# A change to a kernel

A Trainium2 kernel in raw Bass. Each change is traced through the code before it is run; then its result is given, and at the end why.

## The inputs

From the reference program:

~~~python
kernel_name = 'mk_seq_postln_d1_jaxref_r4_5eac0b'
~~~

The reference program's inputs, by name, type and shape:

~~~text
L0_attn_x: float32 [8, 1024, 256]
L0_attn_wq: float32 [256, 256]
L0_attn_wk: float32 [256, 256]
L0_attn_wv: float32 [256, 256]
L0_attn_wo: float32 [256, 256]
L0_ffn_k0: bool [512, 1024]
L0_ffn_k1: bool [1024, 1024]
L0_ffn_k2: bool [1024, 256]
L0_ffn_s0: float32 []
L0_ffn_s1: float32 []
L0_ffn_s2: float32 []
~~~

## The kernel

This version passes the check below. Parts that the changes do not touch are left out, as marked.

~~~python
from contextlib import ExitStack
import concourse.bass as bass
from concourse import mybir
import numpy as np
F32, BF16, F16, U8 = mybir.dt.float32, mybir.dt.bfloat16, mybir.dt.float16, mybir.dt.uint8
ALU, ACT, AX = mybir.AluOpType, mybir.ActivationFunctionType, mybir.AxisListType
P = 128
B, S, D = 8, 1024, 256
H, HD = 16, 16
T = S // P
F = 1024
HG = 4
G = H // HG
NC = D // P
BANK = 512
EPS = 1e-5
LOWEST = -3.0e38
SCALE = float(HD) ** -0.5
Q_PARTS = (0, 1, 2, 0, 1, 0)
K_PARTS = (0, 0, 0, 1, 1, 2)
KR = HD * len(Q_PARTS)
KM = KR + 3
W1_SCALE = 1.0 / 16
OUT_FACTOR = 2.0 * 2.0 * 2.0 / W1_SCALE
def spread(n, i, of):
    return n * (i + 1) // of - n * i // of
ST_UNITS = (
    ((0, 0, 512, 0),),
# ... lines 29 to 37 left out
NU = len(ST_UNITS)
DIAG = tuple(tuple(c for k, a, b, c in u if a == k * P) for u in ST_UNITS)
MASKED = tuple(u for u in range(NU) if DIAG[u])
MX_UNITS = (
# ... lines 42 to 50 left out
)
NMX = len(MX_UNITS)
TURN_LATER = 2
MX_ORDER = []
for g in range(G):
    for n in range(HG * NMX):
        MX_ORDER.append((g, n // NMX, n % NMX))
        if g > 0 and n == TURN_LATER - 1:
            MX_ORDER.append((g - 1, None, None))
MX_ORDER.append((G - 1, None, None))
MXB = len(MX_ORDER)
TURN_AT = [MX_ORDER.index((g, None, None)) for g in range(G)]
ROPE_BESIDE = (3, 3, 3, 3, 2, 0, 0, 0)
MX_BESIDE = ((0, 0, 0, 0, 0, 4, 4, 4, 2, 2, 2, 2), (5, 5, 5, 5, 5, 5, 5, 5, 2, 2, 2, 1))
MX_MLP = sum(map(sum, MX_BESIDE))
MX_FIRST = TURN_AT[0] + 1
OT_UNIT, XT_UNIT = 3, 6
def shares(total, weights):
    sums = [sum(weights[:i]) for i in range(len(weights) + 1)]
    return tuple(total * b // sums[-1] - total * a // sums[-1] for a, b in zip(sums, sums[1:]))
MX_AT = shares(MXB - 1 - MX_MLP, (1, 2, 3, 3, 4, 4, 4, 4, 4) + (4, 4, 4, 1, 4, 4, 1, 4, 4)
               + (4, 4, 4, 1, 4, 4, 1, 0, 0)) + (0,) * NU
MX_AT_FIRST = (shares(TURN_AT[1] + 1 - MX_FIRST, (4, 4, 4, 4, 4, 4, 4))
               + shares(MXB - 1 - TURN_AT[1] - 1, (4, 4) + (4, 4, 4, 1, 4, 4, 1, 4, 4) + (4, 4, 4, 1, 4, 4, 1))
               + (0,) * (2 + NU))
assert len(MX_AT) == len(MX_AT_FIRST) == G * NU
STACK_OF = (0, 1, 2, 0)
V_ROW = HD + 1
LAG = 2
RING = 3
def take(steps, n):
    if steps is not None:
        for _ in range(n):
            next(steps, None)
def first(b):
    return isinstance(b, int) and b == 0
def build(nc, x, wq, wk, wv, wo, k0, k1, k2, s0, s1, s2, cos, sin, ident, tri, out, scratch):
    with ExitStack() as ctx:
        def sb(name, shape, dt):
            return ctx.enter_context(nc.sbuf_tensor(name, shape, dt))
        def sem(name):
            return ctx.enter_context(nc.semaphore(name))
        psum = ctx.enter_context(nc.psum_tensor("psum", [P, 8, BANK], F32))
# ... lines 94 to 115 left out
        v_ones = v_all[:, :, 0:H * V_ROW].rearrange("p t (h d) -> p t h d", d=V_ROW)
        parts = sb("parts", [P, 2, 3, S], BF16)
        q_st = sb("q_st", [P, 3, HG, S], BF16)
        k_st = sb("k_st", [P, 3, HG, S], BF16)
        rope_buf = sb("rope_buf", [P, 3, S], F32)
        swapped, turned, rest = rope_buf[:, 0, :], rope_buf[:, 1, :], rope_buf[:, 2, :]
# ... lines 122 to 162 left out
        turned_done = sem("turned_done")
        hi_done, rest_done, mid_done = sem("hi_done"), sem("rest_done"), sem("mid_done")
        parts_done = sem("parts_done")
        stored = [sem("stored0"), sem("stored1")]
# ... lines 167 to 192 left out
        NMASK = len(MASKED)
        def stacked_value(b, g):
            return b * 384 + 192 * (1 + (g == 3)) if STACK_OF[g] == 0 else b * 192 + 192
        block = ctx.enter_context(nc.Block())
        @block.sync
        def _(sp):
# ... lines 199 to 213 left out
            def store_parts(b, n):
                sp.wait_ge(parts_done, b * 4 + n + 1)
                sp.sem_inc(sp_passed, 1)
                sp.dma_start(scratch[n // 2, n % 2].rearrange("r p n -> p r n"), parts[:, n % 2, :, :])\
                    .then_inc(stored[n % 2], 16)
            def stack(b, g):
                c, row, buf = g // 2, (g % 2) * HG * HD, STACK_OF[g]
                if row == 0:
                    for qk in range(2):
                        sp.wait_ge(stored[qk], b * 32 + 16 * c + 16)
                        sp.sem_inc(sp_passed, 1)
                if g == 3:
# ... lines 226 to 234 left out
            def max_rows(b, g):
                sp.wait_ge(m_split, b * 4 + g + 1)
                sp.sem_inc(sp_passed, 1)
                for r in range(3):
                    sp.dma_start(q_st[KR + r:KR + r + 1, STACK_OF[g], :, :].rearrange("p j (t n) -> p (j t) n", n=P),
                                 m_parts[:, r, :]).then_inc(m_rows, 16)
            def load_x(nxt):
                sp.wait_ge(x_kept, nxt)
                sp.sem_inc(sp_passed, 1)
                sp.wait_ge(xt_mm, nxt * 2)
                sp.sem_inc(sp_passed, 1)
                sp.dma_start(x_in[:, :, :], x[nxt].rearrange("(t p) d -> p t d", p=P)).then_inc(x_loaded, 16)
            def store_out(f, c):
                sp.wait_ge(out_done, f * 8 + 4 * (c + 1))
                sp.sem_inc(sp_passed, 1)
                sp.dma_start(out[f, c * BANK:(c + 1) * BANK, :].rearrange("(t p) d -> p t d", p=P), y[:, :, :])\
                    .then_inc(out_stored, 16)
            def one(b, f, last=False):
                stack(b, 0)
                stack(b, 1)
                store_parts(b, 2)
                store_parts(b, 3)
                stack(b, 2)
                if not last:
                    load_x(b + 1)
                if f is not None:
                    store_out(f, 0)
                max_rows(b, 0)
                if f is not None:
                    store_out(f, 1)
                max_rows(b, 1)
                stack(b, 3)
                max_rows(b, 2)
                max_rows(b, 3)
                if not last:
                    store_parts(b + 1, 0)
                    store_parts(b + 1, 1)
# ... lines 272 to 281 left out
        def _(pe):
            def turn(dst, src):
                return pe.matmul(dst, src, id_sb[:, :], start=True, stop=True, is_transpose=True,
                                 skip_group_check=True)
            def turn_x(b, h):
                if h == 0:
                    pe.wait_ge(x_loaded, b * 16 + 16)
                elif first(b):
                    pe.wait_ge(xt_copied, 1)
                for c in range(NC):
                    for t in range(4):
                        mm = turn(psum[:, 4 + c, t * P:(t + 1) * P], x_in[:, 4 * h + t, c * P:(c + 1) * P])
                mm.then_inc(xt_mm, 1)
            def project_v(b, h):
                if h:
                    pe.wait_ge(v_copied, b * 2 + 1)
                elif first(b):
                    pe.wait_ge(xt_copied, 2)
                else:
                    pe.wait_ge(exp_done, b * 72 - 1)
                for t in range(4 * h, 4 * h + 4):
                    for c in range(NC):
                        mm = pe.matmul(psum[:, t // 2 - 2 * h, (t % 2) * D:(t % 2 + 1) * D],
                                       x_t[:, c, t * P:(t + 1) * P], w_qkv[:, c, 0, :],
                                       start=(c == 0), stop=(c == NC - 1), skip_group_check=True)
                mm.then_inc(v_mm, 1)
            def project_qk(b, n, h):
                bank = 6 if n == 3 else 4
                if h == 0:
                    if n == 0:
                        pe.wait_ge(xt_copied, b * 2 + 2)
                        if not first(b):
                            pe.wait_ge(mx_read, b * MXB)
                    elif n == 1:
                        pe.wait_ge(cos_done, b * 4 + 1)
                        if not first(b):
                            pe.wait_ge(normed, b * 4 - 1)
                    elif first(b):
                        pe.wait_ge(cos_done, 2)
                    else:
                        pe.wait_ge(res_done, b * T - (4 if n == 2 else 0))
                for c in range(NC):
                    mm = pe.matmul(psum[:, bank + h, :],
                                   w_qkv[:, c, 1 + n % 2, (n // 2) * P:(n // 2 + 1) * P],
                                   x_t[:, c, h * BANK:(h + 1) * BANK],
                                   start=(c == 0), stop=(c == NC - 1), skip_group_check=True)
                if h:
                    mm.then_inc(qk_mm, 1)
            def turn_x1(f, h):
                if h == 0:
                    pe.wait_ge(at_copied, f * 2 + 2)
                pe.wait_ge(x1_done, f * T + 4 * h + 4)
                for c in range(NC):
                    for t in range(4):
                        mm = turn(psum[:, 2 * h + c, t * P:(t + 1) * P], x1[:, 4 * h + t, c * P:(c + 1) * P])
                mm.then_inc(x1t_mm, 1)
            def mlp(f, k, steps=None):
                n = 0
                def bank():
                    nonlocal n
                    if n < 4:
                        if k == 0:
                            pe.wait_ge(x1_lo_done, f * 2 + 1 + n // 2)
                        else:
                            pe.wait_ge(y_done, f * 8 + n + 1)
                    elif n < 20:
                        pe.wait_ge(h_lo, f * 32 + 16 * k + n - 3)
                    n += 1
                    return (n - 1) % 4
                for o in range(F // P):
                    q = bank()
                    for c in range(NC):
                        for a in (x1_hi, x1_lo):
                            mm = pe.matmul(psum[:, q, :], w0[:, c, o * P:(o + 1) * P],
                                           a[:, c, k * BANK:(k + 1) * BANK],
                                           start=(c == 0 and a is x1_hi), stop=(c == NC - 1 and a is x1_lo),
                                           skip_group_check=True)
                    mm.then_inc(ff_mm, 1)
                for o in range(F // P):
                    q = bank()
                    for c in range(F // P):
                        if o == 0:
                            pe.wait_ge(h_lo, f * 32 + 16 * k + c + 1)
                        for i, a in enumerate(h1):
                            mm = pe.matmul(psum[:, q, :], w1[:, c, o * P:(o + 1) * P], a[:, c, :],
                                           start=(c == 0 and i == 0), stop=(c == 7 and i == 1),
                                           skip_group_check=True)
                        if c == 7:
                            mm.then_inc(ff_mm, 1)
                        take(steps, spread(MX_BESIDE[k][o], c, 8))
                for t in range(4):
                    q = bank()
                    for c in range(F // P):
                        if t == 0:
                            pe.wait_ge(h_lo, f * 32 + 16 * k + 8 + c + 1)
                        for i, a in enumerate(h2):
                            mm = pe.matmul(psum[:, q, 0:D], a[:, c, t * P:(t + 1) * P], w2[:, c, :],
                                           start=(c == 0 and i == 0), stop=(c == 7 and i == 1),
                                           skip_group_check=True)
                        if c == 7:
                            mm.then_inc(ff_mm, 1)
                        take(steps, spread(MX_BESIDE[k][8 + t], c, 8))
            def maxima(b):
                for e, (g, j, u) in enumerate(MX_ORDER):
                    buf = STACK_OF[g]
                    if j == u == 0:
                        pe.wait_ge(stacked[buf], stacked_value(b, g))
                    if j is None:
                        pe.wait_ge(mx_read, b * MXB + e - 1)
                        pe.wait_ge(m_found, b * 4 + g + 1)
                        turn(psum[:, 4 + e % 2, 0:P], m_col[:, :]).then_inc(mx_mm, 1)
                        yield
                        continue
                    if e == 0:
                        pe.wait_ge(cos_done, b * 4 + 3)
                    elif e >= 2:
                        pe.wait_ge(mx_read, b * MXB + e - 1)
                    for t, a, end, col in MX_UNITS[u]:
                        mm = pe.matmul(psum[:, 4 + e % 2, col:col + end - a],
                                       q_st[0:KR, buf, j, t * P:(t + 1) * P], k_st[0:KR, buf, j, a:end],
                                       start=True, stop=True, skip_group_check=True)
                    mm.then_inc(mx_mm, 1)
                    yield
            def scores_t(b, f, g, u, h):
                if u == 0 and h == 0:
                    pe.wait_ge(m_rows, b * 192 + 48 * (g + 1))
                if g > 0 or u > 0:
                    pe.wait_ge(exp_done, b * 72 + 18 * g + 2 * u + h - 1)
                elif f is not None:
                    pe.wait_ge(y_done, f * 8 + 6 + 2 * h)
                else:
                    pe.wait_ge(v_copied, 2)
                for i in range(2):
                    for t, a, e, col in ST_UNITS[u]:
                        mm = pe.matmul(psum[:, 2 * h + i, col:col + e - a],
                                       k_st[0:KM, STACK_OF[g], 2 * h + i, t * P:(t + 1) * P],
                                       q_st[0:KM, STACK_OF[g], 2 * h + i, a:e],
                                       start=True, stop=True, skip_group_check=True)
                mm.then_inc(st_mm, 1)
            def times_v(b, g, u):
                if g == 0 and u == 0:
                    pe.wait_ge(cos_done, b * 4 + 4)
                elif g > 0 and u < 2:
                    pe.wait_ge(o_copied, b * 8 + 2 * g - 1 + u)
                pe.wait_ge(exp_done, b * 72 + 18 * g + 2 * u + 2)
                if u in MASKED:
                    pe.wait_ge(mask_done, b * 4 * NMASK + NMASK * g + MASKED.index(u) + 1)
                for t, a, e, col in ST_UNITS[u]:
                    bank, first = a // BANK, a - a // BANK * BANK
                    for j in range(HG):
                        mm = pe.matmul(psum[32 * j:32 * j + 32, 6 + bank, first:first + e - a],
                                       v_all[:, t, (HG * g + j) * V_ROW:(HG * g + j) * V_ROW + 32],
                                       probs[:, (NU * g + u) % RING, j, col:col + e - a],
                                       start=(t == 0), stop=(u == NU - 1 or (bank == 0 and u == 4)),
                                       skip_group_check=True)
                mm.then_inc(pv_done, 1)
            def turn_o(b, g):
                pe.wait_ge(o_copied, b * 8 + 2 * g + 2)
                q = 4 if g < G - 1 else 2
                for t in range(T):
                    mm = turn(psum[:, q + t // 4, (t % 4) * P:(t % 4 + 1) * P], o_t[:, t * P:(t + 1) * P])
                mm.then_inc(ot_mm, 1)
            def attention(b, f, steps, last):
                taken = MX_MLP if f is not None else MX_FIRST
                for g in range(G):
                    for u in range(NU):
                        n = (MX_AT if f is not None else MX_AT_FIRST)[NU * g + u]
                        ot = u == OT_UNIT and g > 0
                        xt = u == XT_UNIT and g in (1, 2) and not last
                        if g == G - 1 and u == 0 and not last:
                            project_qk(b + 1, 0, 0)
                            project_qk(b + 1, 0, 1)
                        scores_t(b, f, g, u, 0)
                        if u == OT_UNIT + 1 and 0 < g < G - 1:
                            pe.wait_ge(normed, b * 4 + g)
                        if u == XT_UNIT + 1 and g in (1, 2) and not last:
                            pe.wait_ge(xt_copied, (b + 1) * 2 + g)
                        if ot or xt:
                            take(steps, n)
                            taken += n
                            pe.wait_ge(mx_read, b * MXB + taken)
                            if g == G - 1 and not last:
                                pe.wait_ge(cos_done, (b + 1) * 4 + 1)
                            if ot:
                                turn_o(b, g - 1)
                            else:
                                turn_x(b + 1, g - 1)
                            n = 0
                        else:
                            take(steps, spread(n, 0, 3))
                        scores_t(b, f, g, u, 1)
                        take(steps, spread(n, 1, 3))
                        if u >= LAG:
                            times_v(b, g, u - LAG)
                        elif g > 0:
                            times_v(b, g - 1, NU - LAG + u)
                        take(steps, spread(n, 2, 3))
                        if not ot and not xt:
                            taken += n
                        if g == G - 2 and u == XT_UNIT + 1:
                            take(steps, 1)
                            taken += 1
                        if g == G - 1 and u in (4, 5) and not last:
                            project_qk(b + 1, 1, u - 4)
                assert taken == MXB
                for u in range(NU - LAG, NU):
                    times_v(b, G - 1, u)
            def out_project(b, f, last):
                if not last:
                    project_v(b + 1, 0)
                pe.wait_ge(exp_done, b * 72 + 72)
                turn_o(b, G - 1)
                if not last:
                    project_v(b + 1, 1)
                pe.wait_ge(normed, b * 4 + 4)
                for h in range(2):
                    if h == 1 and not last:
                        pe.wait_ge(v_copied, (b + 1) * 2 + 2)
                    for c in range(NC):
                        for t in range(4):
                            mm = turn(psum[:, 2 - 2 * h + c, t * P:(t + 1) * P],
                                      attn[:, 4 * h + t, c * P:(c + 1) * P])
                    mm.then_inc(at_mm, 1)
                if not last:
                    pe.wait_ge(cos_done, (b + 1) * 4 + 2)
                pe.wait_ge(mx_read, b * MXB + MXB)
                pe.wait_ge(o_copied, b * 8 + 8)
                for t in range(T):
                    if t % 4 == 0:
                        pe.wait_ge(at_copied, b * 2 + t // 4 + 1)
                    for c in range(NC):
                        mm = pe.matmul(psum[:, 4 + t // 2, (t % 2) * D:(t % 2 + 1) * D],
                                       attn_t[:, c, t * P:(t + 1) * P], w_o[:, c, :],
                                       start=(c == 0), stop=(c == NC - 1), skip_group_check=True)
                    mm.then_inc(wo_mm, 1)
            def one(b, f, last=False):
                steps = maxima(b)
                project_qk(b, 2, 0)
                project_qk(b, 2, 1)
                project_qk(b, 3, 0)
                if f is not None:
                    turn_x1(f, 0)
                    project_qk(b, 3, 1)
                    turn_x1(f, 1)
                    mlp(f, 0, steps)
                    mlp(f, 1, steps)
                else:
                    project_qk(b, 3, 1)
                    take(steps, MX_FIRST)
                attention(b, f, steps, last)
                out_project(b, f, last)
            pe.wait_ge(id_in, 16)
# ... lines 534 to 548 left out
            turn_x1(B - 1, 1)
            mlp(B - 1, 0)
            mlp(B - 1, 1)
        @block.scalar
        def _(act):
            def copy_xt(b, h):
                act.wait_ge(xt_mm, b * 2 + h + 1)
                act.activation(x_t[:, :, h * BANK:(h + 1) * BANK], psum[:, 4:6, :], ACT.Copy).then_inc(xt_copied, 1)
            def copy_v(b, h):
                act.wait_ge(v_mm, b * 2 + h + 1)
                act.activation(v_ones[:, 4 * h:4 * h + 4, :, 0:HD],
                               psum[:, 0:2, :].rearrange("p b (t h d) -> p (b t) h d", t=2, d=HD),
                               ACT.Copy).then_inc(v_copied, 1)
            def turn_x1(f):
                for h in range(2):
                    act.wait_ge(x1t_mm, f * 2 + h + 1)
                    act.activation(x1_hi[:, :, h * BANK:(h + 1) * BANK], psum[:, 2 * h:2 * h + 2, :], ACT.Copy)\
                        .then_inc(x1_hi_done, 1)
            def mlp(f, k):
                for n in range(16):
                    act.wait_ge(ff_mm, f * 40 + 20 * k + n + 1)
                    h = (h1 if n < 8 else h2)[0]
                    act.activation(h[:, n % 8, :], psum[:, n % 4, :], ACT.Relu).then_inc(h_hi, 1)
            def exps(b, g, u, h):
                act.wait_ge(st_mm, b * 72 + 18 * g + 2 * u + h + 1)
                U = NU * g + u
                if U >= RING and h == 0:
                    act.wait_ge(pv_done, b * 36 + U - RING + 1)
                act.activation(probs[:, U % RING, 2 * h:2 * h + 2, :], psum[:, 2 * h:2 * h + 2, :], ACT.Exp,
                               scale=SCALE).then_inc(exp_done, 1)
            def copy_o(b, g, h):
                act.wait_ge(pv_done, b * 36 + NU * g + (5 if h == 0 else NU))
                if g > 0:
                    act.wait_ge(ot_mm, b * 4 + g)
                act.activation(o_t[:, h * BANK:(h + 1) * BANK], psum[:, 6 + h, :], ACT.Copy).then_inc(o_copied, 1)
            def attention(b, last):
                for g in range(G):
                    for u in range(NU):
                        if u == LAG and g > 0:
                            copy_o(b, g - 1, 1)
                        exps(b, g, u, 0)
                        if u == XT_UNIT and g in (1, 2) and not last:
                            copy_xt(b + 1, g - 1)
                        exps(b, g, u, 1)
                        if u == NU - 1:
                            copy_o(b, g, 0)
                copy_o(b, G - 1, 1)
                if not last:
                    copy_v(b + 1, 0)
                    copy_v(b + 1, 1)
                for h in range(2):
                    act.wait_ge(at_mm, b * 2 + h + 1)
                    act.activation(attn_t[:, :, h * BANK:(h + 1) * BANK], psum[:, 2 - 2 * h:4 - 2 * h, :], ACT.Copy)\
                        .then_inc(at_copied, 1)
            def one(b, f, last=False):
                if f is not None:
                    turn_x1(f)
                    mlp(f, 0)
                    mlp(f, 1)
                attention(b, last)
            for h in range(2):
                copy_xt(0, h)
            act.wait_ge(pool_ready, 1)
            for h in range(2):
                copy_v(0, h)
            act.wait_ge(setup_step, 8)
            act.activation(w1[:, :, :], k1_u8, ACT.Identity, scale=w1_scale[:, 0:1], bias=w1_bias[:, 0:1])\
                .then_inc(weights_ready, 1)
            act.activation(w2[:, :, :], k2_u8, ACT.Identity, scale=2.0, bias=minus_one[:, 0:1])\
                .then_inc(weights_ready, 1)
            act.activation(w0[:, :, :], w0_diff, ACT.Copy, scale=s_sign[:, 0:1]).then_inc(weights_ready, 1)
            act.wait_ge(weights_ready, 3)
            one(0, None)
            with act.Fori(0, B - 2) as i:
                one(i + 1, i)
            one(B - 1, B - 2, last=True)
            turn_x1(B - 1)
            mlp(B - 1, 0)
            mlp(B - 1, 1)
        @block.gpsimd
        def _(pool):
            pool.memset(v_all[:, :, :], 1.0).then_inc(pool_ready, 1)
            def keep_x(b):
                pool.wait_ge(x_loaded, b * 16 + 16)
                if not first(b):
                    pool.wait_ge(res_done, b * T)
                pool.sem_inc(pool_passed, 1)
                pool.tensor_copy(x_res[:, :, :], x_in[:, :, :]).then_inc(x_kept, 1)
            def times_sin(b, n):
                pool.wait_ge(swap_done, b * 4 + n + 1)
                if n or not first(b):
                    pool.wait_ge(parts_done, b * 4 + n)
                pool.tensor_tensor(rest, swapped, sin_sb[:, :], ALU.mult).then_inc(sin_done, 1)
            def inv_std(done, eps_ready, n, dst, src, width):
                pool.wait_ge(eps_ready, n)
                pool.tensor_tensor(dst, src, minus_half[:, 0:width], ALU.pow).then_inc(done, 1)
            def masks(b, g, which=MASKED):
                for u in which:
                    pool.wait_ge(exp_done, b * 72 + 18 * g + 2 * u + 2)
                    pool.sem_inc(pool_passed, 1)
                    for col in DIAG[u]:
                        blk = probs[:, (NU * g + u) % RING, :, col:col + P]
                        op = pool.affine_select(out=blk, in_=blk, compare_op=ALU.is_ge, fill=0.0, base=0,
                                                pattern=[[0, HG], [1, P]], channel_multiplier=-1)
                    op.then_inc(mask_done, 1)
            def one(b, f, last=False):
                keep_x(b)
                times_sin(b, 2)
                times_sin(b, 3)
                if f is not None:
                    inv_std(rstd2_done, eps2_done, f * 2 + 1, rstd2[:, :], var_eps2[:, :], 4)
                    inv_std(rstd2_done, eps2_done, f * 2 + 2, rstd2[:, :], var_eps2[:, :], 4)
                for g in range(G - 1):
                    masks(b, g)
                masks(b, G - 1, MASKED[:1])
                if not last:
                    times_sin(b + 1, 0)
                masks(b, G - 1, MASKED[1:])
                if not last:
                    times_sin(b + 1, 1)
                for h in range(2):
                    inv_std(rstd_done, eps_done, b * 2 + h + 1, rstd[:, 4 * h:4 * h + 4], var_eps[:, 4 * h:4 * h + 4], 4)
            pool.wait_ge(ready, 1)
            pool.wait_ge(tables_in, 16 * 3)
            times_sin(0, 0)
            times_sin(0, 1)
            one(0, None)
            with pool.Fori(0, B - 2) as i:
                one(i + 1, i)
            one(B - 1, B - 2, last=True)
            inv_std(rstd2_done, eps2_done, (B - 1) * 2 + 1, rstd2[:, :], var_eps2[:, :], 4)
            inv_std(rstd2_done, eps2_done, (B - 1) * 2 + 2, rstd2[:, :], var_eps2[:, :], 4)
        @block.vector
        def _(dve):
            dumps = [0]
            SWAP = [i ^ 1 for i in range(32)]
            def rope(b, n):
                bank = 6 if n == 3 else 4
                ps = psum[:, bank:bank + 2, :].rearrange("p b n -> p (b n)")
                dve.wait_ge(qk_mm, b * 4 + n + 1)
                dve.sem_inc(dve_passed, 1)
                dve.stream_shuffle(swapped, ps, SWAP).then_inc(swap_done, 1)
                yield
                if n or not first(b):
                    dve.wait_ge(parts_done, b * 4 + n)
                dve.tensor_tensor(turned, ps, cos_sb[:, :], ALU.mult).then_inc(cos_done, 1)
                yield
                dve.wait_ge(cos_done, b * 4 + n + 1)
                dve.wait_ge(sin_done, b * 4 + n + 1)
                dve.tensor_tensor(turned, turned, rest, ALU.add).then_inc(turned_done, 1)
                yield
                if n >= 2 or not first(b):
                    dve.wait_ge(stored[n % 2], b * 32 + (n // 2) * 16)
                dve.wait_ge(turned_done, b * 4 + n + 1)
                dve.tensor_copy(parts[:, n % 2, 0, :], turned).then_inc(hi_done, 1)
                yield
                dve.wait_ge(hi_done, b * 4 + n + 1)
                dve.tensor_tensor(rest, turned, parts[:, n % 2, 0, :], ALU.subtract).then_inc(rest_done, 1)
                yield
                dve.wait_ge(rest_done, b * 4 + n + 1)
                dve.tensor_copy(parts[:, n % 2, 1, :], rest).then_inc(mid_done, 1)
                yield
                dve.wait_ge(mid_done, b * 4 + n + 1)
                dve.tensor_tensor(parts[:, n % 2, 2, :], rest, parts[:, n % 2, 1, :], ALU.subtract)\
                    .then_inc(parts_done, 1)
                yield
            def turn_x1(f):
                for h in range(2):
                    dve.wait_ge(x1_hi_done, f * 2 + h + 1)
                    dve.tensor_tensor(x1_lo[:, :, h * BANK:(h + 1) * BANK], psum[:, 2 * h:2 * h + 2, :],
                                      x1_hi[:, :, h * BANK:(h + 1) * BANK], ALU.subtract).then_inc(x1_lo_done, 1)
            def mlp(f, k, late=None, steps=None, norm_of_before=None):
                def lo(n):
                    h = h1 if n < 8 else h2
                    dve.wait_ge(h_hi, f * 32 + 16 * k + n + 1)
                    dve.scalar_tensor_tensor(out=h[1][:, n % 8, :], in0=psum[:, n % 4, :], scalar=0.0,
                                             in1=h[0][:, n % 8, :], op0=ALU.max, op1=ALU.subtract)\
                        .then_inc(h_lo, 1)
                for n in range(8):
                    if n in (1, 2, 4) and k == 1:
                        take(norm_of_before, 1)
                    lo(n)
                for n in range(8):
                    if n:
                        lo(7 + n)
                    if k == 0:
                        take(late, ROPE_BESIDE[n])
                    take(steps, MX_BESIDE[k][n])
                lo(15)
                if k == 0:
                    dve.wait_ge(out_stored, f * 32 + 16)
                else:
                    dve.wait_ge(out_stored, f * 32 + 32)
                for t in range(4):
                    take(steps, MX_BESIDE[k][8 + t])
                    dve.wait_ge(ff_mm, f * 40 + 20 * k + 17 + t)
                    dve.scalar_tensor_tensor(out=y[:, t, :], in0=psum[:, t, 0:D], scalar=factor[:, 0:1],
                                             in1=x1[:, 4 * k + t, :], op0=ALU.mult, op1=ALU.add)\
                        .then_inc(y_done, 1)
            def norm2(f, k):
                for t in range(4):
                    dve.wait_ge(y_done, f * 8 + 4 * k + t + 1)
                    dve.bn_stats(stats2[:, t, :], y[:, t, :]).then_inc(stat2_done, 1)
                yield
                for t in range(4):
                    dve.wait_ge(stat2_done, f * 8 + 4 * k + t + 1)
                    dve.sem_inc(dve_passed, 1)
                    dve.bn_aggr(mean_var2[:, t, :], stats2[:, t, :]).then_inc(aggr2_done, 1)
                dve.wait_ge(aggr2_done, f * 8 + 4 * k + 4)
                dve.tensor_scalar(var_eps2[:, :], mean_var2[:, :, 1], EPS, None, ALU.add).then_inc(eps2_done, 1)
                yield
                dve.wait_ge(rstd2_done, f * 2 + k + 1)
                for t in range(4):
                    dve.tensor_scalar(y[:, t, :], y[:, t, :], mean_var2[:, t, 0:1], rstd2[:, t:t + 1],
                                      ALU.subtract, ALU.mult).then_inc(out_done, 1)
                yield
            def maxima(b):
                for e, (g, j, u) in enumerate(MX_ORDER):
# ... lines 767 to 770 left out
                    if j == u == 0 and (g >= 2 or not first(b)):
                        dve.wait_ge(m_found, b * 4 + g - 1)
                    dve.wait_ge(mx_mm, b * MXB + e + 1)
                    bank = 4 + e % 2
                    for t, a, end, col in MX_UNITS[u]:
# ... lines 776 to 787 left out
                    if (j, u) == (HG - 1, NMX - 1):
                        dve.wait_ge(mx_read, b * MXB + e + 1)
                        if g:
                            dve.wait_ge(mx_mm, b * MXB + TURN_AT[g - 1] + 1)
                        elif not first(b):
                            dve.wait_ge(mx_mm, b * MXB)
                        dve.tensor_reduce(m_col[:, 0:HG * T], mx[:, g % 2].rearrange("p j t a -> p (j t) a"), AX.X,
                                          ALU.max).then_inc(m_found, 1)
                    yield
            def split_maxima(b, g, e):
                mt = psum[0:HG * T, 4 + e % 2, 0:P]
                dve.wait_ge(mx_mm, b * MXB + e + 1)
                dve.wait_ge(m_rows, b * 192 + 48 * g)
                dve.tensor_scalar(m_parts[:, 0, :], mt, -1.0, None, ALU.mult).then_inc(m_hi, 1)
                dve.wait_ge(m_hi, b * 4 + g + 1)
                dve.scalar_tensor_tensor(out=m_rest[:, :], in0=mt, scalar=-1.0, in1=m_parts[:, 0, :],
                                         op0=ALU.mult, op1=ALU.subtract).then_inc(mx_read, 1)
                dve.wait_ge(mx_read, b * MXB + e + 1)
                dve.tensor_copy(m_parts[:, 1, :], m_rest[:, :]).then_inc(m_mid, 1)
                dve.wait_ge(m_mid, b * 4 + g + 1)
                dve.tensor_tensor(m_parts[:, 2, :], m_rest[:, :], m_parts[:, 1, :], ALU.subtract)\
                    .then_inc(m_split, 1)
            def normalise(b, g):
                q = 4 if g < G - 1 else 2
                o = psum[:, q:q + 2, :].rearrange("p b (t j d) -> p (b t) j d", t=4, j=HG)
                dve.wait_ge(ot_mm, b * 4 + g + 1)
                if g or not first(b):
                    dve.wait_ge(normed, b * 4 + g)
                dve.reciprocal(recip[:, :, :], o[:, :, :, HD]).then_inc(recip_done, 1)
                dve.wait_ge(recip_done, b * 4 + g + 1)
                if g == 0 and not first(b):
                    dve.wait_ge(at_mm, b * 2)
                dst = attn[:, :, HG * HD * g:HG * HD * (g + 1)].rearrange("p t (j d) -> p t j d", j=HG)
                dve.tensor_tensor(dst, o[:, :, :, 0:HD],
                                  recip[:, :, :].unsqueeze(3).to_broadcast([P, T, HG, HD]), ALU.mult)\
                    .then_inc(normed, 1)
            def attention(b, f, steps, last):
                second_norm = norm2(f, 1) if f is not None else None
                for g in range(G - 1):
                    for u in range(NU):
                        take(steps, (MX_AT if f is not None else MX_AT_FIRST)[NU * g + u])
                        take(second_norm, 1)
                        if u == OT_UNIT and g > 0:
                            normalise(b, g - 1)
                        if g == G - 2 and u == XT_UNIT + 1:
                            take(steps, 1)
                ahead = None if last else rope(b + 1, 0)
                take(ahead, 5)
                normalise(b, G - 2)
                if not last:
                    run(ahead)
                    run(rope(b + 1, 1))
                normalise(b, G - 1)
            def norm1(b):
                for h in range(2):
                    tiles = range(4 * h, 4 * h + 4)
                    for t in tiles:
                        dve.wait_ge(wo_mm, b * T + t // 2 * 2 + 2)
                        if t == 0:
                            dve.wait_ge(x_kept, b + 1)
                            if not first(b):
                                dve.wait_ge(y_done, b * 8)
                                dve.wait_ge(x1t_mm, b * 2)
                        dve.tensor_tensor(x1[:, t, :], psum[:, 4 + t // 2, (t % 2) * D:(t % 2 + 1) * D],
                                          x_res[:, t, :], ALU.add).then_inc(res_done, 1)
                    for t in tiles:
                        dve.wait_ge(res_done, b * T + t + 1)
                        dve.bn_stats(stats[:, t, :], x1[:, t, :]).then_inc(stat_done, 1)
                    for t in tiles:
                        dve.wait_ge(stat_done, b * T + t + 1)
                        dve.sem_inc(dve_passed, 1)
                        dve.bn_aggr(mean_var[:, t, :], stats[:, t, :]).then_inc(aggr_done, 1)
                    dve.wait_ge(aggr_done, b * T + 4 * h + 4)
                    dve.tensor_scalar(var_eps[:, 4 * h:4 * h + 4], mean_var[:, 4 * h:4 * h + 4, 1], EPS, None,
                                      ALU.add).then_inc(eps_done, 1)
                for h in range(2):
                    dve.wait_ge(rstd_done, b * 2 + h + 1)
                    for t in range(4 * h, 4 * h + 4):
                        dve.tensor_scalar(x1[:, t, :], x1[:, t, :], mean_var[:, t, 0:1], rstd[:, t:t + 1],
                                          ALU.subtract, ALU.mult).then_inc(x1_done, 1)
            def run(gen):
                for _ in gen:
                    pass
            def chain(*gens):
                for gen in gens:
                    yield from gen
            def one(b, f, last=False):
                late, steps = chain(rope(b, 2), rope(b, 3)), maxima(b)
                if f is not None:
                    turn_x1(f)
                    mlp(f, 0, late, steps)
                    mlp(f, 1, None, steps, norm2(f, 0))
                else:
                    run(late)
                    take(steps, MX_FIRST)
                attention(b, f, steps, last)
                norm1(b)
            dve.memset(m_col[:, :], 0.0)
            dve.memset(k_st[96:128, :, :, :], 1.0)
            dve.memset(minus_half[:, :], -0.5)
            dve.memset(minus_one[:, :], -1.0)
            dve.memset(mx[:, :, :, :, :], LOWEST).then_inc(ready, 1)
            dve.wait_ge(tables_in, 16 * 3)
            run(rope(0, 0))
            run(rope(0, 1))
            dve.wait_ge(w_in, 16 * 6)
            dve.tensor_tensor(w0_diff, k0_u8[:, 0:2, :], k0_u8[:, 2:4, :], ALU.subtract)\
                .then_inc(setup_step, 1)
            dve.tensor_scalar(s_sign[:, :], s_in[:, :], 0.0, 2.0, ALU.is_ge, ALU.mult).then_inc(setup_step, 1)
# ... lines 897 to 911 left out
            turn_x1(B - 1)
            mlp(B - 1, 0)
            mlp(B - 1, 1, norm_of_before=norm2(B - 1, 0))
            run(norm2(B - 1, 1))
NAMES = ("x", "wq", "wk", "wv", "wo", "k0", "k1", "k2", "s0", "s1", "s2")
def rope_tables():
    inv = (np.float32(1.0) / np.float32(10000.0) ** (np.arange(0, HD, 2, dtype=np.float32) / np.float32(HD)))
    ang = (np.arange(S, dtype=np.float32)[None, :] * inv.astype(np.float32)[:, None]).astype(np.float32)
    row = np.arange(P) % HD
    a = ang[row // 2]
    sign = np.where(row % 2 == 0, -1.0, 1.0)[:, None]
    return np.cos(a.astype(np.float64)).astype(np.float32), (np.sin(a.astype(np.float64)) * sign).astype(np.float32)
def kernel(L0_attn_x, L0_attn_wq, L0_attn_wk, L0_attn_wv, L0_attn_wo, L0_ffn_k0, L0_ffn_k1, L0_ffn_k2,
           L0_ffn_s0, L0_ffn_s1, L0_ffn_s2):
# ... lines 926 to 928 left out
    row, col = np.arange(P)[:, None], np.arange(P)[None, :]
# ... lines 930 to 947 left out
    ins = [nc.dram_tensor(f"in_{n}", a.shape, mybir.dt.from_np(a.dtype), kind="ExternalInput").ap()
           for n, a in arrays.items()]
    out = nc.dram_tensor("out", (B, S, D), F32, kind="ExternalOutput").ap()
    scratch = nc.dram_tensor("scratch", (2, 2, 3, P, S), BF16).ap()
# ... lines 952 to 955 left out
~~~

## The check

Each version is built for the chip and then run in the instruction-level simulator with its race detector on. The run must end, and the outputs must be finite and agree with the reference within bounds. A version can fail by a data race, a semaphore race, a deadlock, NaN or inf, wrong values, a read of memory that it has not written, or a refusal by the build. The simulator fills memory that was never written with NaN and refuses most reads of bytes that still belong to an earlier tile.

## Change 1, to the kernel above

~~~diff
--- before.py
+++ after.py
@@ -60,19 +60,21 @@
 MX_ORDER.append((G - 1, None, None))
 MXB = len(MX_ORDER)
 TURN_AT = [MX_ORDER.index((g, None, None)) for g in range(G)]
-ROPE_BESIDE = (3, 3, 3, 3, 2, 0, 0, 0)
-MX_BESIDE = ((0, 0, 0, 0, 0, 4, 4, 4, 2, 2, 2, 2), (5, 5, 5, 5, 5, 5, 5, 5, 2, 2, 2, 1))
+ROPE_BESIDE = (2, 1, 0, 2, 1, 0, 0, 0)
+ROUND_AT = {10: (2, 0), 11: (2, 1), 14: (3, 0), 15: (3, 1)}
+MX_BESIDE = ((3, 4, 5, 3, 4, 5, 5, 5, 1, 1, 1, 1), (5, 5, 5, 5, 5, 5, 5, 5, 1, 1, 1, 1))
 MX_MLP = sum(map(sum, MX_BESIDE))
 MX_FIRST = TURN_AT[0] + 1
 OT_UNIT, XT_UNIT = 3, 6
 def shares(total, weights):
     sums = [sum(weights[:i]) for i in range(len(weights) + 1)]
     return tuple(total * b // sums[-1] - total * a // sums[-1] for a, b in zip(sums, sums[1:]))
-MX_AT = shares(MXB - 1 - MX_MLP, (1, 2, 3, 3, 4, 4, 4, 4, 4) + (4, 4, 4, 1, 4, 4, 1, 4, 4)
-               + (4, 4, 4, 1, 4, 4, 1, 0, 0)) + (0,) * NU
+MX_AT = shares(MXB - 1 - MX_MLP, (4, 3, 2, 2, 3, 4, 4, 4, 4) + (4, 4, 4, 0, 4, 4, 0, 4, 4)
+               + (4, 4, 4, 0, 4, 4, 0, 0, 0)) + (0,) * NU
 MX_AT_FIRST = (shares(TURN_AT[1] + 1 - MX_FIRST, (4, 4, 4, 4, 4, 4, 4))
-               + shares(MXB - 1 - TURN_AT[1] - 1, (4, 4) + (4, 4, 4, 1, 4, 4, 1, 4, 4) + (4, 4, 4, 1, 4, 4, 1))
+               + shares(MXB - 1 - TURN_AT[1] - 1, (4, 4) + (4, 4, 4, 0, 4, 4, 0, 4, 4) + (4, 4, 4, 0, 4, 4, 0))
                + (0,) * (2 + NU))
+MX_ROPE_FIRST = (0, 0, 4, 0, 6, 0)
 assert len(MX_AT) == len(MX_AT_FIRST) == G * NU
 STACK_OF = (0, 1, 2, 0)
 V_ROW = HD + 1
@@ -426,15 +428,22 @@
                 pe.wait_ge(exp_done, b * 72 + 18 * g + 2 * u + 2)
                 if u in MASKED:
                     pe.wait_ge(mask_done, b * 4 * NMASK + NMASK * g + MASKED.index(u) + 1)
-                for t, a, e, col in ST_UNITS[u]:
-                    bank, first = a // BANK, a - a // BANK * BANK
+                pieces = ST_UNITS[u]
+                if len(pieces) == 1:
+                    (t, a, e, col), = pieces
+                    pieces = ((t, a, a + BANK // 2, col), (t, a + BANK // 2, e, col + BANK // 2))
+                for i, (t, a, e, col) in enumerate(pieces):
+                    bank, at = a // BANK, a % BANK
                     for j in range(HG):
-                        mm = pe.matmul(psum[32 * j:32 * j + 32, 6 + bank, first:first + e - a],
+                        mm = pe.matmul(psum[32 * j:32 * j + 32, 6 + bank, at:at + e - a],
                                        v_all[:, t, (HG * g + j) * V_ROW:(HG * g + j) * V_ROW + 32],
                                        probs[:, (NU * g + u) % RING, j, col:col + e - a],
                                        start=(t == 0), stop=(u == NU - 1 or (bank == 0 and u == 4)),
                                        skip_group_check=True)
+                    if i == 0:
+                        yield
                 mm.then_inc(pv_done, 1)
+                yield
             def turn_o(b, g):
                 pe.wait_ge(o_copied, b * 8 + 2 * g + 2)
                 q = 4 if g < G - 1 else 2
@@ -457,8 +466,7 @@
                         if u == XT_UNIT + 1 and g in (1, 2) and not last:
                             pe.wait_ge(xt_copied, (b + 1) * 2 + g)
                         if ot or xt:
-                            take(steps, n)
-                            taken += n
+                            scores_t(b, f, g, u, 1)
                             pe.wait_ge(mx_read, b * MXB + taken)
                             if g == G - 1 and not last:
                                 pe.wait_ge(cos_done, (b + 1) * 4 + 1)
@@ -466,18 +474,21 @@
                                 turn_o(b, g - 1)
                             else:
                                 turn_x(b + 1, g - 1)
-                            n = 0
+                            assert n == 0
                         else:
-                            take(steps, spread(n, 0, 3))
-                        scores_t(b, f, g, u, 1)
-                        take(steps, spread(n, 1, 3))
+                            take(steps, spread(n, 0, 4))
+                            scores_t(b, f, g, u, 1)
+                            take(steps, spread(n, 1, 4))
                         if u >= LAG:
-                            times_v(b, g, u - LAG)
+                            product = times_v(b, g, u - LAG)
                         elif g > 0:
-                            times_v(b, g - 1, NU - LAG + u)
-                        take(steps, spread(n, 2, 3))
-                        if not ot and not xt:
-                            taken += n
+                            product = times_v(b, g - 1, NU - LAG + u)
+                        else:
+                            product = None
+                        for i in range(2):
+                            take(product, 1)
+                            take(steps, spread(n, 2 + i, 4))
+                        taken += n
                         if g == G - 2 and u == XT_UNIT + 1:
                             take(steps, 1)
                             taken += 1
@@ -485,7 +496,7 @@
                             project_qk(b + 1, 1, u - 4)
                 assert taken == MXB
                 for u in range(NU - LAG, NU):
-                    times_v(b, G - 1, u)
+                    take(times_v(b, G - 1, u), 2)
             def out_project(b, f, last):
                 if not last:
                     project_v(b + 1, 0)
@@ -564,8 +575,18 @@
                     act.wait_ge(x1t_mm, f * 2 + h + 1)
                     act.activation(x1_hi[:, :, h * BANK:(h + 1) * BANK], psum[:, 2 * h:2 * h + 2, :], ACT.Copy)\
                         .then_inc(x1_hi_done, 1)
-            def mlp(f, k):
+            def round_part(b, n, part):
+                if part == 0:
+                    act.wait_ge(stored[n % 2], b * 32 + 16)
+                    act.wait_ge(turned_done, b * 4 + n + 1)
+                    act.activation(parts[:, n % 2, 0, :], turned, ACT.Copy).then_inc(hi_done, 1)
+                else:
+                    act.wait_ge(rest_done, b * 4 + n + 1)
+                    act.activation(parts[:, n % 2, 1, :], rest, ACT.Copy).then_inc(mid_done, 1)
+            def mlp(f, k, b=None):
                 for n in range(16):
+                    if b is not None and n in ROUND_AT:
+                        round_part(b, *ROUND_AT[n])
                     act.wait_ge(ff_mm, f * 40 + 20 * k + n + 1)
                     h = (h1 if n < 8 else h2)[0]
                     act.activation(h[:, n % 8, :], psum[:, n % 4, :], ACT.Relu).then_inc(h_hi, 1)
@@ -603,8 +624,11 @@
             def one(b, f, last=False):
                 if f is not None:
                     turn_x1(f)
-                    mlp(f, 0)
+                    mlp(f, 0, b)
                     mlp(f, 1)
+                else:
+                    for n, part in ROUND_AT.values():
+                        round_part(b, n, part)
                 attention(b, last)
             for h in range(2):
                 copy_xt(0, h)
@@ -639,6 +663,13 @@
                 if n or not first(b):
                     pool.wait_ge(parts_done, b * 4 + n)
                 pool.tensor_tensor(rest, swapped, sin_sb[:, :], ALU.mult).then_inc(sin_done, 1)
+            def less(dst, a, b):
+                return pool.tensor_tensor(dst, a, b, ALU.subtract)
+            def split(b, n):
+                pool.wait_ge(hi_done, b * 4 + n + 1)
+                less(rest, turned, parts[:, n % 2, 0, :]).then_inc(rest_done, 1)
+                pool.wait_ge(mid_done, b * 4 + n + 1)
+                less(parts[:, n % 2, 2, :], rest, parts[:, n % 2, 1, :]).then_inc(parts_done, 1)
             def inv_std(done, eps_ready, n, dst, src, width):
                 pool.wait_ge(eps_ready, n)
                 pool.tensor_tensor(dst, src, minus_half[:, 0:width], ALU.pow).then_inc(done, 1)
@@ -654,7 +685,9 @@
             def one(b, f, last=False):
                 keep_x(b)
                 times_sin(b, 2)
+                split(b, 2)
                 times_sin(b, 3)
+                split(b, 3)
                 if f is not None:
                     inv_std(rstd2_done, eps2_done, f * 2 + 1, rstd2[:, :], var_eps2[:, :], 4)
                     inv_std(rstd2_done, eps2_done, f * 2 + 2, rstd2[:, :], var_eps2[:, :], 4)
@@ -690,15 +723,17 @@
                 dve.stream_shuffle(swapped, ps, SWAP).then_inc(swap_done, 1)
                 yield
                 if n or not first(b):
-                    dve.wait_ge(parts_done, b * 4 + n)
+                    dve.wait_ge(parts_done if n == 0 else rest_done, b * 4 + n)
                 dve.tensor_tensor(turned, ps, cos_sb[:, :], ALU.mult).then_inc(cos_done, 1)
                 yield
                 dve.wait_ge(cos_done, b * 4 + n + 1)
                 dve.wait_ge(sin_done, b * 4 + n + 1)
                 dve.tensor_tensor(turned, turned, rest, ALU.add).then_inc(turned_done, 1)
                 yield
-                if n >= 2 or not first(b):
-                    dve.wait_ge(stored[n % 2], b * 32 + (n // 2) * 16)
+                if n >= 2:
+                    return
+                if not first(b):
+                    dve.wait_ge(stored[n % 2], b * 32)
                 dve.wait_ge(turned_done, b * 4 + n + 1)
                 dve.tensor_copy(parts[:, n % 2, 0, :], turned).then_inc(hi_done, 1)
                 yield
@@ -826,7 +861,8 @@
                 for g in range(G - 1):
                     for u in range(NU):
                         take(steps, (MX_AT if f is not None else MX_AT_FIRST)[NU * g + u])
-                        take(second_norm, 1)
+                        if g > 0 or u >= 2:
+                            take(second_norm, 1)
                         if u == OT_UNIT and g > 0:
                             normalise(b, g - 1)
                         if g == G - 2 and u == XT_UNIT + 1:
@@ -878,8 +914,10 @@
                     mlp(f, 0, late, steps)
                     mlp(f, 1, None, steps, norm2(f, 0))
                 else:
-                    run(late)
-                    take(steps, MX_FIRST)
+                    for n in MX_ROPE_FIRST:
+                        take(late, 1)
+                        take(steps, n)
+                    take(steps, MX_FIRST - sum(MX_ROPE_FIRST))
                 attention(b, f, steps, last)
                 norm1(b)
             dve.memset(m_col[:, :], 0.0)
~~~

### Trace

1. Hunks in order.
 - Constants: `ROPE_BESIDE` is now (2,1,0,2,1,0,0,0), and `ROUND_AT` and `MX_ROPE_FIRST` are new. `MX_BESIDE`, `MX_AT` and `MX_AT_FIRST` are re-weighted.
 - `times_v` becomes a generator. One-piece units are cut into two 256-column matmul sets on banks 6/7, and `first` is renamed `at`.
 - PE `attention`: `scores_t(...,1)` is issued before `turn_o`/`turn_x`, steps are spread over 4, and the products are taken in two parts. The tail uses `take(..., 2)`.
 - ACT: `round_part` reads `turned`/`rest`, writes `parts` 0 and 1, and increments `hi_done`/`mid_done`. It is called from `mlp(f, 0, b)` or before attention.
 - Pool: `split` writes `rest` and `parts` 2, and increments `rest_done`/`parts_done`.
 - DVE `rope`: n>=2 stops after the add, and `turned` is guarded by `rest_done` for n>0.
 - DVE `attention`: `second_norm` starts at u=2. DVE `one`: a new first-pass interleave.

2. Step counts. `ROPE_BESIDE` sums to 6. `chain(rope(b,2), rope(b,3))` now yields 3+3, so six `take` calls reach the second add. `MX_ROPE_FIRST` has six entries, each taking one. `MX_MLP` is 34+4+40+4 = 82. `len(MX_AT) == G * NU` gives NU=9. `MX_UNITS` is left out. If it has nine units, MXB is 148, `TURN_AT` is 38, 75, 112, 147 and the share is 148-1-82 = 65. Then 82+65+1 = 148 meets `assert taken == MXB`. The telescoping sum in `shares` makes that equality hold for any MXB.

3. Does `assert n == 0` fire? It is reached for u=3 with g=1,2,3 and u=6 with g=1,2. The weights at those places are 0, so both floors in `shares` are equal and n=0. In `MX_AT_FIRST`, 7+2 entries precede the g=1 row, and its zeros are again at u=3 and 6. It closes.

4. Buffer `turned`. DVE n=3 overwrites it after `rest_done >= b*4+3`. That count comes from Pool's `less(rest, turned, ...)`, issued behind `hi_done >= b*4+3`, which comes from the ACT copy that reads `turned`. Both readers are covered. For n=1 and n=2 the wait is met by DVE's own subtract. For n=0 of b+1, `parts_done >= (b+1)*4` covers `split(b, 3)`.

5. Buffers `rest` and `swapped`. `split` overwrites `rest` after `hi_done`, which follows `turned_done`, the add that read `rest`. `times_sin(b, 3)` waits `parts_done >= b*4+3`, after ACT's middle copy and Pool's last read. The shuffle for n=3 overwrites `swapped` after DVE's earlier wait `sin_done >= b*4+3`. Pool's second `less` reads another Pool instruction's `rest`, ordered by `rest_done`, then ACT, then `mid_done`. It closes.

6. Buffer `parts`. For n=2,3 the old value b*32+(n//2)*16 equals `b*32 + 16`, which ACT now waits for. Pool's part 2 follows through `hi_done` and `mid_done`. DVE for b+1 waits `stored >= (b+1)*32`.

7. Can increments by two engines meet one wait wrongly? `parts_done` counts +1,+2 come from DVE. Pool's +3 is behind `times_sin(b, 2)`, which waits for `parts_done >= b*4+2`, and DVE's +5 is behind `parts_done >= (b+1)*4`. `rest_done`, `hi_done` and `mid_done` follow the same chain. No semaphore race appears.

8. Deadlock in `mlp(f, 0)`. ACT at n=10 waits for `turned_done` b*4+3, which DVE issues after `lo(8)`, needing only Relu 8. ACT at n=11 waits for `rest_done`, which Pool gives after `hi_done`. DVE after `lo(10)` waits for the same count. After `lo(11)` DVE needs `sin_done` b*4+4, behind `mid_done` from ACT n=11, which comes before Relu 11. ACT n=14 needs `turned_done` b*4+4, issued after `lo(11)`. PE's first maxima step waits for `cos_done` b*4+3, taken by DVE right after `lo(7)`, whose products PE has already issued. No cycle.

9. Earlier maxima. With MXB=148, turn 1 (e=75) falls in `mlp(f, 1)`, o=7. It needs `m_rows >= b*192+48`. SP reaches `max_rows(b, 0)` after `store_parts`, `stack(b, 2)`, `load_x` and `store_out(f, 0)`. The last waits for `out_done` f*8+4, given by `norm2(f, 0)` at n=4. The waits in `stack` are partly left out, and the printed ones close. `store_out(f, 1)` is fed at u=4 of g=0, before e=112 is due.

10. PE reorder. At u=6, `scores_t(...,1)` waits for `exp_done` +18g+12, the exps through u=5. ACT then stands in `copy_xt` for `xt_mm`, which PE issues next. `turn_o` waits for `o_copied`, issued on ACT before the exps of u=2. Banks 4/5 see no maxima step until `normed` or `xt_copied` at the next unit, as n=0. It closes.

11. `times_v` as a generator. The first `take` runs the waits and piece 0. The second runs the rest and `then_inc(pv_done, 1)`, so the count per unit stays one. The operands `at:at + e - a` and `col:col+256` stay inside the bank.

12. What do the accumulate flags do once a unit is cut? Unit 0 is ((0, 0, 512, 0),), so its pieces are (0,0,256,0) and (0,256,512,256). Both have t=0, and both matmuls for each j carry `start=(t == 0)` = True. The Trainium skill's PSUM page states that a `first_mm` matmul clears the written bits of the whole 2 KiB bank on the quadrants it writes, leaving the data. For j=0:
 - Piece 0 writes bank 6, partitions 0-31, columns 0-255, and sets their bits.
 - Piece 1 has start=True on the same bank and quadrant. It clears the bits of columns 0-511, then sets only 256-511.
 - The t=1 product, whose causal range begins at column 128, has start=False. At columns 128-255 the bits are clear, so it overwrites the t=0 sum instead of adding to it.
 Before the change, one start covered all 512 columns and every bit stayed set.

13. Does something else restore the first half? No memset of banks 6/7 stands in the printed code, and every later t has start=False. Columns 0-127 receive only t=0 and stay right. Queries 128-255 lose keys 0-127 in both the numerator and the ones-column denominator. The result stays finite but is a softmax over the wrong keys. The t=0 unit of bank 7 is in left-out lines. If it is one piece, columns 512-767 suffer likewise. `skip_group_check=True` suppresses the group check, and no access is unordered.

14. Weighing. The handover of rounding to ACT and Pool, the counts and the reorder all close. The one fault is the second `start` in a bank whose first half is an open accumulation. It occurs on every schedule, for every batch and head group. It yields finite, deterministic errors in whole query rows, large enough for a comparison to notice since up to half or more of the keys vanish. The forecast is wrong values. The remaining doubt is whether the simulator clears bits bank-wide as the chip does.

Verdict before the run: it gives wrong values (chance of passing: 24 in 100).

### Result

The version deadlocked.

~~~text
DeadlockException: Deadlock detected!
simulate(): machine quiescent with 44 timeline(s) still parked — deadlock:
  core 0 I-10475: parked on SemWait { wait: SyncWait { sync_type: semaphore, id: 133, ant_name: Some("st_mm"), wait_mode: sem_ge_reg, wait_value: None, wait_reg: Some("Activation_tmp_6478") }, receive_overhead_ns: 4 }
  core 0 I-2692: parked on SemWait { wait: SyncWait { sync_type: semaphore, id: 135, ant_name: Some("mask_done"), wait_mode: sem_ge_reg, wait_value: None, wait_reg: Some("PE_tmp_2689") }, receive_overhead_ns: 29 }
[cut]
~~~

## Trying a fix

The message parks an Activation wait on `st_mm` (I-10475) and a PE wait on `mask_done` (I-2692); both values are registers, so the pass is inside `Fori`. The rest is cut. With nine units in `MX_UNITS` (likely), group 0 has 3, 2, 2, 2 steps. `if g > 0 or u >= 2` moves `eps2_done` f*2+2 from u=1 to u=3. At u=2 PE issues one step, then `times_v(b, 0, 0)` waits for `mask_done`. Pool masks only after its second `inv_std`, which needs that `eps2_done`. DVE stands before it, awaiting the `mx_mm` of u=2's second step. The norm must precede PE's first product; starting at u=1 still leaves that step between, so the gate goes. The second `start` of step 12 is mended too.

~~~diff
--- before.py
+++ after.py
@@ -439,5 +439,5 @@
                                        v_all[:, t, (HG * g + j) * V_ROW:(HG * g + j) * V_ROW + 32],
                                        probs[:, (NU * g + u) % RING, j, col:col + e - a],
-                                       start=(t == 0), stop=(u == NU - 1 or (bank == 0 and u == 4)),
+                                       start=(t == 0 and at == 0), stop=(u == NU - 1 or (bank == 0 and u == 4)),
                                        skip_group_check=True)
                     if i == 0:
@@ -862,6 +862,5 @@
                     for u in range(NU):
                         take(steps, (MX_AT if f is not None else MX_AT_FIRST)[NU * g + u])
-                        if g > 0 or u >= 2:
-                            take(second_norm, 1)
+                        take(second_norm, 1)
                         if u == OT_UNIT and g > 0:
                             normalise(b, g - 1)
~~~

`eps2_done` now follows only the steps of u=0 and u=1, which PE issues before any product, so Pool reaches its masks. No count changes. With `at == 0`, one start clears each bank and quadrant, and the second piece overwrites on cleared bits. This rests on the `t == 0` unit of bank 7 starting at column 512, which is in a left-out line, and on the simulator clearing bits over the whole bank. Both are likely; a further hidden wait is the smaller risk. Chance of passing: 82 in 100.

The patched version passed the check.

The run ended with values in bounds; it does not prove the `at == 0` hunk alone, and no chip ran it. The patch cures the cycle but gives up the later start of the second norm. "The norm must precede PE's first product" is too strong: a mend in Pool, with the first units' masks ahead of the second `inv_std`, would also free that product. The count of `MX_UNITS` and the start column in bank 7 were guesses.

## Why change 1 failed

The deciding rule comes from the code: each engine's stream stops at an unmet wait, so nothing that raises `eps2_done` may stand behind a step that PE issues only after a product waiting on that count through Pool. Before the change, the takes at u=0 and u=1 raised it with only steps that PE issues ahead of its first product. Since the cycle is in the semaphores, a chip would hang too.

The second `start` has its own rule, the one that step 12 takes from the Trainium skill's PSUM page. Before the change, unit 0 was one matmul per head, so its bank had one start in each quadrant.

The trace in hindsight. No step checked the delayed second norm for a cycle. Step 1 listed "`second_norm` starts at u=2", but step 8 looked for cycles only in `mlp(f, 0)`. Step 9 said "`store_out(f, 1)` is fed at u=4 of g=0", which is false: DVE stops at u=2 and never gets there. Step 14 then called the second `start` "The one fault", which is false too, and so its forecast of wrong values missed the deadlock.

Following `eps2_done` to Pool's f*2+2 wait, on to `masks`, `mask_done` and PE's product at u=2, would have shown the cycle.

Steps 12 and 13 found a separate fault, which the Trainium skill's PSUM page supports for a chip. Its effect was never seen: the failing version deadlocked before any output could be compared, and the patched version mends both at once.

To carry over. When a generator's `take` is moved later between engines' interleaved steps, follow the semaphore it raises through every in-order engine behind it, and check that no step taken before it depends on that chain.
